# A change to a kernel

A Trainium2 kernel in raw Bass. Each change is traced through the code before it is run; then its result is given, and at the end why.

## The inputs

From the reference program:

~~~python
kernel_name = 'mk_hybrid_d1_jaxref_r8_807b40'
~~~

The reference program's inputs, by name, type and shape:

~~~text
L0_attn_a_x: float32 [2, 2048, 128]
L0_attn_a_w_qkv: float32 [128, 3072]
L0_attn_a_w_conv: float32 [16, 1, 13, 1]
L0_attn_a_w_fc: float32 [1024, 128]
L0_attn_a_b_fc: float32 [128]
L0_attn_b_W_attn: float32 [128, 384]
L0_attn_b_b_attn: float32 [384]
L0_attn_b_W_proj: float32 [128, 128]
L0_attn_b_b_proj: float32 [128]
L0_ffn_w_gate: float32 [352, 128]
L0_ffn_w_up: float32 [352, 128]
L0_ffn_w_down: float32 [128, 352]
~~~

## The kernel

This version passes the check below. Parts that the changes do not touch are left out, as marked.

~~~python
from contextlib import ExitStack
import concourse.bass as bass
from concourse import mybir
F32 = mybir.dt.float32
BF16 = mybir.dt.bfloat16
ALU = mybir.AluOpType
ACT = mybir.ActivationFunctionType
AX = mybir.AxisListType.X
P = 128
B, N = 2, 2048
NT = N // P
TILES = B * NT
H, DH, M = 16, 64, 32
SEG = N // M
HM = H * M
# ... lines 16 to 23 left out
HG = 4
U = HG * B
CH = H * DH // P
ITERS = 6
F = 352
FK = (P, P, F - 2 * P)
BLK = 16
# ... lines 31 to 43 stand in the diff
        class Signals(dict):
            def __missing__(self, name):
                self[name] = ctx.enter_context(nc.semaphore(name))
                return self[name]
        s = Signals()
        def need(eng, name, value):
            if not (isinstance(value, int) and value <= 0):
                eng.wait_ge(s[name], value)
        X = sb("X", [P, TILES, P])
        eye = sb("eye", [P, P])
        stats = sb("stats", [P, TILES, 6])
        ln = sb("ln", [P, 10, TILES])
        lnc = sb("lnc", [P, 4])
        rstd, shift = ln[:, 8, :], ln[:, 9, :]
        arena = sb("arena", [P, HG * B * NG * GRP])
        used = [0]
        def part(n):
            used[0] += n
            return arena[:, used[0] - n:used[0]]
# ... lines 63 to 71 left out
        used[0] = 0
        Q = part(2 * NQ).rearrange("p (s n) -> p s n", s=2)
        XQ = part(2 * NQ).rearrange("p (s n) -> p s n", s=2)
        QT = part(8 * P).rearrange("p (s c n) -> p s c n", s=2, c=4)
        grid = part(2 * NQ).rearrange("p (s n) -> p s n", s=2)
# ... lines 77 to 93 stand in the diff
        row = sb("row", [1, 4])
        ones = sb("ones", [1, P])
# ... lines 96 to 106 stand in the diff
        S1v, A1v = (t[0:WI, :].rearrange("p (w n) -> p w n", w=NW) for t in (S1, A1))
# ... lines 108 to 134 stand in the diff
            return psf[:, k * 512:(k + n) * 512].rearrange("p (u n) -> p u n", n=width)
        def has_x(j):
            return not isinstance(j, int) or j < TILES
        def has_h(j):
            return not isinstance(j, int) or LAG <= j <= LAST_STEP
        def later(j, k):
            return not isinstance(j, int) or j >= k
        def columns(j):
# ... lines 143 to 148 stand in the diff
            for j in range(2 * LAG):
                step(j, j % 2)
            with eng.Fori(LAG, TILES // 2 - 1) as i:
# ... lines 152 to 157 left out
        def _(sp):
            xv = x_d.rearrange("b (t p) c -> p (b t) c", p=P)
            for b in range(B):
                sp.dma_start(X[:, b * NT:(b + 1) * NT, :],
                             xv[:, b * NT:(b + 1) * NT, :]).then_inc(s[f"x_loaded{b}"], 16)
            sp.wait_ge(s["wn_zeroed"], 1)
            for j, w in enumerate((wg_d, wu_d)):
                sp.dma_start(wn[:, 3 * j * P:(3 * j + 2) * P].rearrange("p (c n) -> p c n", n=P),
# ... lines 166 to 172 stand in the diff
            sp.dma_start(wqkvT, wqkvT_d.rearrange("(c p) n -> p c n", p=P)).then_inc(s["a_loaded"], 16)
            sp.dma_start(wfc[:, :, :], wfc_d.rearrange("(c p) n -> p c n", p=P)).then_inc(s["a_loaded"], 16)
# ... lines 175 to 183 stand in the diff
                sp.wait_ge(s["ffn_x_done"], TILES + n * (k + 1))
                sp.dma_start(ov[:, n * k:n * (k + 1), :], X[:, n * k:n * (k + 1), :]).then_inc(s["stored"], 16)
            sp.wait_ge(s["stored"], 64)
        @block.gpsimd
        def _(g):
            tt = nc.gpsimd.tensor_tensor
            def quantise_back(off, mov, grd, dst, lo, hi, k, n):
                nb = (hi - lo) // BLK
                g.wait_ge(s["moved_done"], n)
                tt(out=grd[:, lo:hi], in0=mov[:, lo:hi], in1=off[:, lo:hi], op=ALU.subtract).then_inc(s["grid_done"], 1)
                g.wait_ge(s["grid_done"], n)
                tt(out=dst[:, lo:hi].rearrange("p (k j) -> p k j", j=BLK),
                   in0=grd[:, lo:hi].rearrange("p (k j) -> p k j", j=BLK),
                   in1=blk[:, 2 + k, 0:nb].unsqueeze(2).broadcast_to([P, nb, BLK]), op=ALU.mult).then_inc(s["quant_done"], 1)
# ... lines 198 to 208 left out
            for b in range(B):
                g.memset(XNT[:, b, 0:HALO], 0.0)
                g.memset(XNT[:, b, HALO + N:NPAD], 0.0)
# ... lines 212 to 222 stand in the diff
                me, m2e, mo, m2o = (stats[:, :, k] for k in (1, 2, 4, 5))
                def const(k):
                    return lnc[:, k:k + 1].broadcast_to([P, TILES])
# ... lines 226 to 230 left out
                for k, (o, i0, i1, op) in enumerate(steps):
                    need(g, "moment_step", (p * len(steps) + k) if k else 0)
                    tt(out=ln[:, o, :], in0=i0, in1=i1, op=op).then_inc(s["moment_step"], 1)
# ... lines 234 to 262 stand in the diff
        def _(a):
            act = nc.scalar.activation
            def held(name, value):
                a.wait_ge(s[name], value)
                a.nop(nofuse=True)
            for k in range(TILES // 4):
                a.wait_ge(s["xnT_done"], 4 * k + 4)
                b, t = divmod(4 * k, NT)
                act(XNT[:, b, HALO + t * P:HALO + (t + 4) * P], ps[:, k % 2, :], ACT.Copy).then_inc(s["xnT_copied"], 1)
            a.wait_ge(s["ratio_done"], 1)
            act(offset[:, 0:NWT], kv[:, 0:NWT], ACT.Abs, scale=RND).then_inc(s["abs_done"], 1)
            a.wait_ge(s["wT_done"], 1)
            act(wguT[:, :].rearrange("p (g n) -> p g n", g=2), ps[:, 2:4, 0:F], ACT.Copy)
# ... lines 276 to 282 stand in the diff
                    ACT.Copy, scale=c).then_inc(s["landmarks_copied"], 1)
            for k, (t, c) in enumerate(((G1, DH ** -0.5), (G3, 1.0))):
# ... lines 285 to 289 left out
            for k in range(2):
                a.wait_ge(s["mh_done"], k + 1)
                act(Mh[:, CH * k:CH * (k + 1), :], banks(4 + 2 * k, 2, P), ACT.Copy).then_inc(s["mh_copied"], 1)
            a.wait_ge(s["a2_shifted"], 1)
            act(a2[:, :, :], a2[:, :, :], ACT.Exp).then_inc(s["a2_exp"], 1)
            a.wait_ge(s["aT_done"], 1)
            act(aT_bd, banks(4, 2, P), ACT.Copy).then_inc(s["aT_copied"], 1)
            with a.Fori(0, ITERS) as i:
                for hf in range(2):
                    held("YT_done", 2 * i + hf + 1)
                    act(yT[:, 4 * hf:4 * hf + 4, :], banks(2 + hf, 1, P), ACT.Copy).then_inc(s["YT_copied"], 1)
                for hf in range(2):
                    held("z_done", 2 * i + hf + 1)
                    act(z[:, 4 * hf:4 * hf + 4, :], banks(hf, 1, P), ACT.Copy, scale=0.25).then_inc(s["z_copied"], 1)
# ... lines 304 to 367 left out
            def ffn(p):
                t0 = p * TILES
                def normalise(j, k):
                    if later(j, 2):
                        held("ratio_done", count(p, j) - 2)
                    act(Q[:, k, 0:P].unsqueeze(1), X[:, bass.ds(j, 1), :], ACT.Identity, scale=rstd[:, bass.ds(j, 1)],
                        bias=shift[:, bass.ds(j, 1)]).then_inc(s["x_normed"], 1)
                def step(j, k):
# ... lines 376 to 388 left out
                    if later(j, 1) and (has_x(j - 1) or has_h(j - 1)):
# ... lines 390 to 396 left out
                        act(QT[:, 1 - k, lo // P:hi // P, :], ps[:, 5 - k, lo:hi].rearrange("p (c n) -> p c n", n=P),
                            ACT.Copy).then_inc(s["qT_copied"], 1)
                    if later(j, LAG + 3):
                        held("down_done", t0 + j - LAG - 2)
                        act(X[:, bass.ds(j - LAG - 3, 1), :], ps[:, 7 - k, 0:P].unsqueeze(1),
                            ACT.Copy).then_inc(s["ffn_x_done"], 1)
                a.wait_ge(s["moment_step"], 22 * (p + 1))
# ... lines 404 to 445 stand in the diff
            tt, ts, stt = nc.vector.tensor_tensor, nc.vector.tensor_scalar, nc.vector.scalar_tensor_tensor
            reduce, copy, recip = nc.vector.tensor_reduce, nc.vector.tensor_copy, nc.vector.reciprocal
# ... lines 448 to 452 left out
            def scales(nb, k, n):
                v.wait_ge(s["absmax_done"], n)
                ts(out=blk[:, 2 + k, 0:nb], in0=blk[:, 0, 0:nb], scalar1=1.0 / 6.0, scalar2=1e-12,
                   op0=ALU.mult, op1=ALU.max).then_inc(s["scale_done"], 1)
            def reciprocals(nb, k, n):
                v.wait_ge(s["scale_done"], n)
                recip(out=blk[:, 1, 0:nb], in_=blk[:, 2 + k, 0:nb]).then_inc(s["recip_done"], 1)
            def ratios(src, rat, lo, hi, n):
                nb = (hi - lo) // BLK
                v.wait_ge(s["recip_done"], n)
                stt(out=by_block(rat, lo, hi), in0=by_block(src, lo, hi), scalar=TIE,
                    in1=blk[:, 1, 0:nb].unsqueeze(2).broadcast_to([P, nb, BLK]), op0=ALU.mult,
                    op1=ALU.mult).then_inc(s["ratio_done"], 1)
# ... lines 466 to 487 left out
            for b in range(B):
                v.wait_ge(s["xnT_copied"], NT // 4 * (b + 1))
                reduce(out=xl[:, b, :], in_=XNT[:, b, HALO:HALO + N].rearrange("p (m l) -> p m l", l=SEG),
                       axis=AX, op=ALU.add).then_inc(s["landmark_sums"], 1)
# ... lines 492 to 616 left out
            def ffn(p):
                t0 = p * TILES
                def step(j, k):
# ... lines 620 to 622 left out
                    nb = (hi - lo) // BLK
                    if has_h(j):
                        v.wait_ge(s["silu_done"], t0 + j - LAG + 1)
                        tt(out=Q[:, k, P:NQ], in0=sil, in1=ps[:, 2 * k + 1, 0:F], op=ALU.mult).then_inc(s["h_filled"], 1)
# ... lines 627 to 645 left out
                    if now:
                        reciprocals(nb, k, n)
# ... lines 648 to 737 stand in the diff
                if t % 4 == 0:
                    need(pe, "xnT_copied", k - 1)
                tp(ps[:, k % 2, (t % 4) * P:(t % 4 + 1) * P], XN[:, t, :], eye[:, :]).then_inc(s["xnT_done"], 1)
# ... lines 741 to 749 left out
            pe.wait_ge(s["landmark_sums"], B)
# ... lines 751 to 756 left out
            pe.wait_ge(s["xnT_copied"], TILES // 4)
            for r in range(2):
                for u in range(U):
# ... lines 760 to 771 stand in the diff
                last.then_inc(s["g_done"], 1)
            for k in range(2):
                for c in range(CH):
                    last = mm(banks(4 + 2 * k, 2, P)[:, c, :], wqkvT[DH * k:DH * (k + 1), 2 * CH + c, :],
                              wfc[DH * k:DH * (k + 1), c, :], start=True, stop=True)
                last.then_inc(s["mh_done"], 1)
# ... lines 778 to 787 left out
            mm(ps[:, 7, 0:1], ones[:, :], row[:, 3:4], start=True, stop=True).then_inc(s["norm_spread"], 1)
# ... lines 789 to 907 left out
            def ffn(p):
                t0 = p * TILES
                def step(j, k):
# ... lines 911 to 933 left out
                    if has_x(j):
# ... lines 935 to 937 left out
                        for g in range(2):
                            last = mm(ps[:, 2 * k + g, 0:F], QT[:, k, 0, :], wguT[:, g * F:(g + 1) * F], start=True, stop=True)
                        last.then_inc(s["up_done"], 1)
                ffn_steps(pe, step, LAST_STEP + 1)
# ... lines 942 to 1001 stand in the diff
def kernel(**inputs):
    import numpy as np
# ... lines 1004 to 1009 left out
    for t in range(KW):
        for m in range(WO):
# ... lines 1012 to 1018 stand in the diff
        "battn": w["L0_attn_b_b_attn"], "wproj": w["L0_attn_b_W_proj"], "bproj": w["L0_attn_b_b_proj"],
# ... lines 1020 to 1025 stand in the diff
    nc = bacc.Bacc("TRN2", target_bir_lowering=False, num_devices=1)
    args = {f"{k}_d": nc.dram_tensor(f"in_{k}", a.shape, mybir.dt.from_np(a.dtype), kind="ExternalInput").ap()
            for k, a in arrays.items()}
    out = nc.dram_tensor("out", _OUT, F32, kind="ExternalOutput").ap()
    build(nc, out_d=out, **args)
    r = run_bass_kernel_spmd(nc, [{f"in_{k}": a for k, a in arrays.items()}], core_ids=[0])
    return r.results[0]["out"]
~~~

## The check

Each version is built for the chip and then run in the instruction-level simulator with its race detector on. The run must end, and the outputs must be finite and agree with the reference within bounds. A version can fail by a data race, a semaphore race, a deadlock, NaN or inf, wrong values, a read of memory that it has not written, or a refusal by the build. The simulator fills memory that was never written with NaN and refuses most reads of bytes that still belong to an earlier tile. The race detector takes semaphore waits and drains, with what follows from them, as order. Queue order serves between TensorE's matmuls and transposes, except in the row-tile case below; on another engine it does not order a compute instruction's write after an earlier compute instruction's read, whatever the distance. It also counts as data races, when nothing orders them, two engines on one PSUM bank and 32-partition quadrant, reads included; two matmuls from different row tiles of one tiling mode into one bank and quadrant; and two Pool instructions in which different Q7 cores both read or both write the same 16 partitions, the cores being counted from each operand's start partition. A wait on an engine's compute instruction covers its earlier compute instructions. Most reads of SBUF or PSUM bytes last written under another tensor's name are refused, padding included.

## Change 1, to the kernel above

~~~diff
--- before.py
+++ after.py
@@ -31,13 +31,16 @@
 LAG = 4
 LAST_STEP = TILES + LAG - 1
 HB, D = 16, 8
-J = D + 1
-PIECES = ((0, 6), (6, 11), (11, 16))
+QD = 4
+QW = QD * P
+RG = 4
+HR = HB // RG
+VW = D + HR * D
 RND = 4194304.0
 RND_MIN = RND * (1.0 + 2.0 ** -7)
 TIE = 1.0 - 2.0 ** -23
 def build(nc, x_d, wqkv_d, wqkvT_d, band_d, wfc_d, bfc_d, wattn_d, battn_d, wproj_d, bproj_d,
-          wg_d, wu_d, wd_d, eye_d, scaled_eye_d, tri_d, blockmask_d, valid_d, centre_d, out_d):
+          wg_d, wu_d, wd_d, eye_d, scaled_eye_d, tri_d, blockmask_d, headones_d, rowhead_d, valid_d, centre_d, out_d):
     with ExitStack() as ctx:
         def sb(name, shape, dt=F32):
             return ctx.enter_context(nc.sbuf_tensor(name, shape, dt))
@@ -77,17 +80,17 @@
         ratio, moved, sil = part(NQ), part(NQ), part(F)
         wqkv = sb("wqkv", [P, 2 * H * DH])
         atw = wqkv[:, 0:2 * HG * P].rearrange("p (s g n) -> p s g n", s=2, g=HG)
-        wfc = sb("wfc", [P, CH, P])
         bfc = sb("bfc", [P, P])
         band = sb("band", [WI, H, WO])
         centre = sb("centre", [WI, WO])
         valid = sb("valid", [WI, NG * NW])
         xl = sb("xl", [P, B, M])
-        qbd = sb("qbd", [P, CH, B, 2 * M])
-        kbd = sb("kbd", [P, CH, B, 2 * M])
         G1 = sb("G1", [P, B, HM])
-        G3 = sb("G3", [P, B, HM])
-        Mh = sb("Mh", [P, H, P])
+        early0, early1 = sb("early0", [P, 3 * CH * P]), sb("early1", [P, 3 * CH * P])
+        qbd_in, kbd_in = (early0[:, k * CH * P:(k + 1) * CH * P].rearrange("p (c b m) -> p c b m", c=CH, b=B) for k in range(2))
+        wfc = early0[:, 2 * CH * P:].rearrange("p (c n) -> p c n", c=CH)
+        Mh = early1[:, 0:H * P].rearrange("p (h n) -> p h n", h=H)
+        G3 = early1[:, H * P:].rearrange("p (b n) -> p b n", b=B)
         a2 = sb("a2", [P, U, M])
         a2s = sb("a2s", [P, 5, U])
         small = sb("small", [P, 4])
@@ -96,11 +99,10 @@
         zT = sb("zT", [P, U, P])
         kI = sb("kI", [P, 3, P])
         g3s = sb("g3s", [P, B, P])
-        y3 = sb("y3", [P, U, P])
-        y3T = sb("y3T", [P, U, P])
+        late = sb("late", [P, 3 * U * P])
+        y3, y3T, W3 = (late[:, k * U * P:(k + 1) * U * P].rearrange("p (u c) -> p u c", u=U) for k in range(3))
         m3 = sb("m3", [P, 3, B])
         Fv = y3
-        W3 = sb("W3", [P, U, P])
         xw = sb("xw", [P, GRP + 2 * HALO])
         S1 = sb("S1", [P, NW * HM])
         A1 = sb("A1", [P, NW * HM])
@@ -108,27 +110,33 @@
         r1 = sb("r1", [WI, 4, NW * H])
         NWT = 6 * P + F
         wn, wq = S1[:, 0:NWT], A1[:, 0:NWT]
+        kv, prod = late[:, 0:NWT], late[:, NWT:2 * NWT]
         wguT = sb("wguT", [P, 2 * F])
         wdT = sb("wdT", [P, 3, P])
         offset = sb("offset", [P, NWT], BF16)
         blk = sb("blk", [P, 4, NWT // BLK])
         wattn = sb("wattn", [P, 3 * P])
-        battn = sb("battn", [P, 3 * P])
+        bias_v = sb("bias_v", [P, P])
+        bias_qk = sb("bias_qk", [P, 4])
         wproj = sb("wproj", [P, P])
-        bproj = sb("bproj", [1, P])
+        bproj = sb("bproj", [P, P])
         tri = sb("tri", [P, P])
-        bmask = sb("bmask", [P, HB * J])
-        qk = sb("qk", [P, 2, 2 * P])
-        phi = sb("phi", [P, 2, 2 * P])
-        vx = sb("vx", [P, 2, HB, J])
-        kv = sb("kv", [P, HB * J * D])
-        state = sb("state", [P, B, HB * J])
-        prod = sb("prod", [P, HB * J * D])
-        mh = Mh[:, :, :].rearrange("p h n -> p (h n)")
-        xb, xbT, qT, yb, ybT = (mh[:, k * P:(k + 1) * P] for k in range(5))
-        neg = mh[:, 5 * P:7 * P]
-        num = mh[:, 7 * P:7 * P + 2 * HB * J].rearrange("p (b h j) -> p b h j", b=2, j=J)
-        den = mh[:, 10 * P:10 * P + 2 * HB].rearrange("p (b h) -> p b h", b=2)
+        blockmask = sb("blockmask", [P, P])
+        headones = sb("headones", [P, HB])
+        rowhead = sb("rowhead", [P, HR])
+        one = sb("one", [P, 1])
+        used[0] = 0
+        xb = part(QW).rearrange("p (k c) -> p k c", c=P)
+        xbT, eq, ek, qk = (part(QW) for _ in range(4))
+        phq, phk, kcum, qn = ([part(QW) for _ in range(2)] for _ in range(4))
+        pk = [part(QW).rearrange("p (k c) -> p k c", c=P) for _ in range(2)]
+        masked = [part(HB * P).rearrange("p (h t) -> p h t", t=P) for _ in range(2)]
+        raw = part(2 * QW)
+        den, rden = (part(QD * HB).rearrange("p (k h) -> p k h", h=HB) for _ in range(2))
+        rdenB = part(QW)
+        state, ynT = ([part(P) for _ in range(2)] for _ in range(2))
+        qbd = [t[:, :].rearrange("p (h t) -> p h t", t=QW) for t in (sb("qbd0", [P, HR * QW]), sb("qbd1", [P, HR * QW]))]
+        vbd = [t[:, 0:QD * HB * VW].rearrange("p (k n) -> p k n", k=QD) for t in (early0, early1)]
         ps = ctx.enter_context(nc.psum_tensor("ps", [P, 8, 512], F32))
         psf = ps[:, :, :].rearrange("p a b -> p (a b)")
         def banks(k, n, width):
@@ -143,6 +151,8 @@
             return (0 if has_x(j) else P), (NQ if has_h(j) else P)
         def count(p, j):
             return p * (LAST_STEP + 1) + j + 2
+        def lin_states(n):
+            return n - n // NT if n > 0 else 0
         def offsets(k):
             return offset[:, k * NQ:(k + 1) * NQ]
         def ffn_steps(eng, step, last):
@@ -166,7 +176,8 @@
                              w[0:2 * P, :].rearrange("(c p) n -> p c n", p=P)).then_inc(s["ffn_loaded"], 16)
                 sp.dma_start(wn[0:FK[2], (3 * j + 2) * P:(3 * j + 3) * P], w[2 * P:F, :]).then_inc(s["ffn_loaded"], 16)
             sp.dma_start(wn[:, 6 * P:NWT], wd_d).then_inc(s["ffn_loaded"], 16)
-            for t, d in ((eye, eye_d), (kI, scaled_eye_d), (valid, valid_d), (tri, tri_d), (bmask, blockmask_d),
+            for t, d in ((eye, eye_d), (kI, scaled_eye_d), (valid, valid_d), (tri, tri_d), (blockmask, blockmask_d),
+                         (headones, headones_d), (rowhead, rowhead_d),
                          (centre, centre_d)):
                 sp.dma_start(t[tuple(slice(None) for _ in t.shape)], d).then_inc(s["consts_loaded"], 16)
             sp.dma_start(wqkv[:, :], wqkv_d[:, 0:2 * H * DH]).then_inc(s["a_loaded"], 16)
@@ -175,9 +186,11 @@
             sp.dma_start(bfc[:, :], bfc_d.rearrange("(a n) -> a n", a=1).to_broadcast([P, P])).then_inc(s["a_loaded"], 16)
             sp.dma_start(band[:, :, :], band_d).then_inc(s["a_loaded"], 16)
             sp.dma_start(wattn[:, :], wattn_d).then_inc(s["b_loaded"], 16)
-            sp.dma_start(battn[:, :], battn_d.rearrange("(a n) -> a n", a=1).to_broadcast([P, 3 * P])).then_inc(s["b_loaded"], 16)
+            for k in range(2):
+                sp.dma_start(bias_qk[:, k:k + 1], battn_d[k * P:(k + 1) * P].rearrange("(p a) -> p a", a=1)).then_inc(s["b_loaded"], 16)
+            sp.dma_start(bias_v[:, :], battn_d[2 * P:3 * P].rearrange("(a n) -> a n", a=1).to_broadcast([P, P])).then_inc(s["b_loaded"], 16)
             sp.dma_start(wproj[:, :], wproj_d).then_inc(s["b_loaded"], 16)
-            sp.dma_start(bproj[:, :], bproj_d.rearrange("(a n) -> a n", a=1)).then_inc(s["b_loaded"], 16)
+            sp.dma_start(bproj[:, :], bproj_d.rearrange("(a n) -> a n", a=1).to_broadcast([P, P])).then_inc(s["b_loaded"], 16)
             ov = out_d.rearrange("b (t p) c -> p (b t) c", p=P)
             for k in range(4):
                 n = TILES // 4
@@ -212,11 +225,10 @@
             for k, c in enumerate((32.0, P * 1e-5, -0.5, float(P) ** 0.5)):
                 g.memset(lnc[:, k:k + 1], c)
             g.memset(ones[:, :], 1.0)
-            g.memset(qbd[:, :, :, :], 0.0)
-            g.memset(kbd[:, :, :, :], 0.0)
+            g.memset(qbd_in, 0.0)
+            g.memset(kbd_in, 0.0)
             g.memset(a_bd, 0.0)
-            g.memset(state[:, :, :], 0.0)
-            g.memset(vx[:, :, :, D:J], 1.0).then_inc(s["filled"], 1)
+            g.memset(one[:, :], 1.0).then_inc(s["filled"], 1)
             g.wait_ge(s["filled"], 1)
             def layernorm_moments(p):
                 g.wait_ge(s["stats_done"], TILES * (p + 1))
@@ -234,29 +246,60 @@
             layernorm_moments(0)
             quantise_back(offset, prod, wn, wq, 0, NWT, 0, 1)
             g.wait_ge(s["a_loaded"], 16 * 5)
-            g.wait_ge(s["consts_loaded"], 16 * 6)
+            g.wait_ge(s["consts_loaded"], 16 * 8)
             tt(out=band[:, :, :], in0=band[:, :, :], in1=centre[:, :].unsqueeze(1).broadcast_to([WI, H, WO]),
                op=ALU.add).then_inc(s["band_done"], 1)
             g.wait_ge(s["xn_done"], TILES)
             tt(out=X[:, :, :], in0=X[:, :, :], in1=bfc[:, :].unsqueeze(1).broadcast_to([P, TILES, P]),
                op=ALU.add).then_inc(s["bfc_added"], 1)
+            for k, name in enumerate(("mh_done", "fv_done")):
+                g.wait_ge(s[name], 2 - k)
+                g.memset(vbd[k], 0.0).then_inc(s["vbd_zeroed"], 1)
             layernorm_moments(1)
             ffn(0)
             layernorm_moments(2)
-            def outer(n, b):
-                g.wait_ge(s["phi_done"], n + 1)
-                for k, (h0, h1) in enumerate(PIECES):
-                    need(g, "prefix_done", 3 * n - 2 + k)
-                    kk = phi[:, b, P + h0 * D:P + h1 * D].rearrange("p (h i) -> p h i", i=D)
-                    tt(out=kv[:, h0 * J * D:h1 * J * D].rearrange("p (h j i) -> p h j i", j=J, i=D),
-                       in0=kk.unsqueeze(2).broadcast_to([P, h1 - h0, J, D]),
-                       in1=vx[:, b, h0:h1, :].unsqueeze(3).broadcast_to([P, h1 - h0, J, D]),
-                       op=ALU.mult).then_inc(s["outer_done"], 1)
-            outer(0, 0)
-            outer(1, 1)
-            with g.Fori(1, NT) as i:
-                outer(2 * i, 0)
-                outer(2 * i + 1, 1)
+            def lin_norm(q):
+                need(g, "lin_xT_done", q)
+                for k in range(QD):
+                    t = q * QD + k
+                    last = nc.gpsimd.tensor_scalar(out=xb[:, k, :], in0=X[:, t, :], scalar1=rstd[:, t:t + 1],
+                                                   scalar2=shift[:, t:t + 1], op0=ALU.mult, op1=ALU.add)
+                last.then_inc(s["lin_xb_done"], 1)
+                g.wait_ge(s["lin_xb_done"], q + 1)
+                tt(out=X[:, q * QD:(q + 1) * QD, :], in0=X[:, q * QD:(q + 1) * QD, :],
+                   in1=bproj[:, :].unsqueeze(1).broadcast_to([P, QD, P]), op=ALU.add).then_inc(s["lin_bias_added"], 1)
+            def lin_cap(q, t, ready, done):
+                g.wait_ge(s[ready], q + 1)
+                nc.gpsimd.tensor_scalar(out=t, in0=t, scalar1=1.0, scalar2=0.0, op0=ALU.min, op1=ALU.max).then_inc(s[done], 1)
+            def lin_qk(q):
+                g.wait_ge(s["lin_kcum_done"], q + 1)
+                need(g, "lin_den_done", q)
+                tt(out=qk, in0=phq[q % 2], in1=kcum[q % 2], op=ALU.mult).then_inc(s["lin_qk_done"], 1)
+            def lin_select(n):
+                g.wait_ge(s["lin_raw_copied"], n + 1)
+                need(g, "lin_num_done", n - 1)
+                nc.gpsimd.affine_select(out=masked[n % 2][:, 8:16, :], in_=raw.rearrange("p (h t) -> p h t", t=P),
+                                        pattern=[[0, 8], [1, P]], compare_op=ALU.is_ge, fill=0.0, base=0,
+                                        channel_multiplier=-1).then_inc(s["lin_masked_pool"], 1)
+            g.wait_ge(s["b_loaded"], 16 * 6)
+            lin_norm(0)
+            lin_cap(0, eq, "lin_eq_done", "lin_eq_capped")
+            lin_cap(0, ek, "lin_ek_done", "lin_ek_capped")
+            lin_norm(1)
+            lin_qk(0)
+            lin_select(0)
+            for n in range(TILES):
+                q, phase = (n + 1) // QD + 1, (n + 1) % QD
+                if n + 1 < TILES:
+                    lin_select(n + 1)
+                if q < TILES // QD:
+                    if phase == 1:
+                        lin_cap(q, eq, "lin_eq_done", "lin_eq_capped")
+                        lin_cap(q, ek, "lin_ek_done", "lin_ek_capped")
+                    if phase == 2:
+                        lin_qk(q)
+                    if phase == 3 and q + 1 < TILES // QD:
+                        lin_norm(q + 1)
             layernorm_moments(3)
             ffn(1)
         @block.scalar
@@ -276,7 +319,7 @@
             act(wdT[:, 0:2, :], ps[:, 4, 0:2 * P].rearrange("p (c n) -> p c n", n=P), ACT.Copy)
             act(wdT[0:FK[2], 2, :], ps[0:FK[2], 4, 2 * P:3 * P], ACT.Copy).then_inc(s["wT_copied"], 1)
             a.wait_ge(s["filled"], 1)
-            for k, (t, c) in enumerate(((qbd, DH ** -0.5 / SEG), (kbd, 1.0 / SEG))):
+            for k, (t, c) in enumerate(((qbd_in, DH ** -0.5 / SEG), (kbd_in, 1.0 / SEG))):
                 a.wait_ge(s["landmarks_done"], k + 1)
                 act(t[0:DH, :, :, 0:M], ps[0:DH, 5 + k, :].rearrange("p (c b m) -> p c b m", b=B, m=M), ACT.Copy, scale=c)
                 act(t[DH:P, :, :, M:2 * M], ps[DH:P, 5 + k, :].rearrange("p (c b m) -> p c b m", b=B, m=M),
@@ -404,42 +447,55 @@
                 normalise(0, 0)
                 ffn_steps(a, step, LAST_STEP + 3)
             ffn(0)
-            def xbT_copy(n):
-                held("xbT_done", n + 1)
-                if not (isinstance(n, int) and n == 0):
-                    held("qkv_done", n)
-                act(xbT[:, :], ps[:, 2, 0:P], ACT.Copy).then_inc(s["xbT_copied"], 1)
-            def elu_exp(n):
-                held("neg_done", n + 1)
-                act(neg[:, :], neg[:, :], ACT.Exp).then_inc(s["neg_exp"], 1)
-            def qT_copy(n):
-                held("qT2_done", n + 1)
-                if not (isinstance(n, int) and n == 0):
-                    held("inter_done", n)
-                act(qT[:, :], ps[:, 4, 0:P], ACT.Copy).then_inc(s["qT2_copied"], 1)
-            def y_out(n, i, b):
-                held("ybT_done", n + 1)
-                act(ybT[:, :], ps[:, 4, 0:P], ACT.Copy).then_inc(s["ybT_copied"], 1)
-                held("proj_done", n + 1)
-                act(X[:, bass.ds(i + b * NT, 1), :], ps[:, 4, 0:P].unsqueeze(1), ACT.Copy).then_inc(s["lin_x_done"], 1)
-            def lin_step(n, i, b, last=False):
-                if not (last and b == 1):
-                    elu_exp(n + 1)
-                    qT_copy(n + 1)
-                if not last:
-                    xbT_copy(n + 2)
-                y_out(n, i, b)
-            xbT_copy(0)
-            elu_exp(0)
-            xbT_copy(1)
-            qT_copy(0)
-            lin_step(0, 0, 0)
-            lin_step(1, 0, 1)
-            with a.Fori(1, NT - 1) as i:
-                lin_step(2 * i, i, 0)
-                lin_step(2 * i + 1, i, 1)
-            lin_step(TILES - 2, NT - 1, 0, last=True)
-            lin_step(TILES - 1, NT - 1, 1, last=True)
+            def lin_xbT(q):
+                a.wait_ge(s["lin_xT_done"], q + 1)
+                need(a, "lin_v_done", q)
+                act(xbT, ps[:, 6, :], ACT.Copy).then_inc(s["lin_xbT_copied"], 1)
+            def lin_exps(q):
+                a.wait_ge(s["lin_q_done"], q + 1)
+                need(a, "lin_phq_done", q)
+                act(eq, ps[:, 7, :], ACT.Exp, bias=bias_qk[:, 0:1]).then_inc(s["lin_eq_done"], 1)
+                a.wait_ge(s["lin_k_done"], q + 1)
+                need(a, "lin_phk_done", q)
+                act(ek, ps[:, 6, :], ACT.Exp, bias=bias_qk[:, 1:2]).then_inc(s["lin_ek_done"], 1)
+            def lin_pk(q):
+                a.wait_ge(s["lin_pkT_done"], q + 1)
+                need(a, "lin_state_added", lin_states((q - 1) * QD))
+                act(pk[q % 2], ps[:, 6, :].rearrange("p (k c) -> p k c", c=P), ACT.Copy).then_inc(s["lin_pk_copied"], 1)
+            def lin_spread(q):
+                a.wait_ge(s["lin_rden_done"], q + 1)
+                need(a, "lin_rdenT_done", q)
+                act(rdenB.rearrange("p (k h i) -> p k h i", k=QD, i=D), rden.unsqueeze(3).broadcast_to([P, QD, HB, D]),
+                    ACT.Copy).then_inc(s["lin_rden_spread"], 1)
+            def lin_raw(n):
+                a.wait_ge(s["lin_s23_done"], n + 1)
+                need(a, "lin_masked_pool", n)
+                act(raw.rearrange("p (a n) -> p a n", a=2), ps[:, 2:4, :], ACT.Copy).then_inc(s["lin_raw_copied"], 1)
+            def lin_yT(n):
+                a.wait_ge(s["lin_num_done"], n + 1)
+                need(a, "lin_proj_done", n - 1)
+                act(ynT[n % 2], ps[:, 5, 0:P], ACT.Copy).then_inc(s["lin_yT_copied"], 1)
+            a.wait_ge(s["b_loaded"], 16 * 6)
+            lin_xbT(0)
+            lin_exps(0)
+            lin_pk(0)
+            lin_spread(0)
+            lin_raw(0)
+            lin_xbT(1)
+            for n in range(TILES):
+                q, phase = (n + 1) // QD + 1, (n + 1) % QD
+                if n + 1 < TILES:
+                    lin_raw(n + 1)
+                if q < TILES // QD:
+                    if phase == 0:
+                        lin_xbT(q)
+                    if phase == 1:
+                        lin_exps(q)
+                    if phase == 2:
+                        lin_pk(q)
+                lin_yT(n)
+                if q < TILES // QD and phase == 2:
+                    lin_spread(q)
             ffn(1)
         @block.vector
         def _(v):
@@ -648,90 +704,100 @@
                         ratios(Q[:, k, :], ratio, lo, hi, n)
                 ffn_steps(v, step, LAST_STEP + (4 if p == 0 else 1))
             ffn(0)
-            def lin_norm(n, i, b):
-                need(v, "xbT_done", n)
-                ts(out=xb[:, :].unsqueeze(1), in0=X[:, bass.ds(i + b * NT, 1), :], scalar1=rstd[:, bass.ds(i + b * NT, 1)],
-                   scalar2=shift[:, bass.ds(i + b * NT, 1)], op0=ALU.mult, op1=ALU.add).then_inc(s["xb_done"], 1)
-            def lin_bias(n, b):
-                v.wait_ge(s["qkv_done"], n + 1)
-                tt(out=qk[:, b, :], in0=ps[:, 3, 0:2 * P], in1=battn[:, 0:2 * P], op=ALU.add)
-                tt(out=vx[:, b, :, 0:D], in0=ps[:, 3, 2 * P:3 * P].rearrange("p (h j) -> p h j", j=D),
-                   in1=battn[:, 2 * P:3 * P].rearrange("p (h j) -> p h j", j=D), op=ALU.add).then_inc(s["qkv_copied"], 1)
-                v.wait_ge(s["qkv_copied"], n + 1)
-                ts(out=neg[:, :], in0=qk[:, b, :], scalar1=0.0, scalar2=None, op0=ALU.min).then_inc(s["neg_done"], 1)
-            def lin_phi(n, b):
-                v.wait_ge(s["neg_exp"], n + 1)
-                stt(out=phi[:, b, :], in0=qk[:, b, :], scalar=0.0, in1=neg[:, :], op0=ALU.max,
-                    op1=ALU.add).then_inc(s["phi_done"], 1)
-            def lin_state(n, b):
-                v.wait_ge(s["state_done"], n + 1)
-                tt(out=state[:, b, :], in0=ps[:, 6 + b, 0:HB * J], in1=bmask[:, :], op=ALU.mult).then_inc(s["state_copied"], 1)
-            def lin_products(n, b, pieces):
-                for k in pieces:
-                    h0, h1 = PIECES[k]
-                    v.wait_ge(s["prefix_done"], 3 * n + k + 1)
-                    w = (h1 - h0) * J * D
-                    q = phi[:, b, h0 * D:h1 * D].rearrange("p (h i) -> p h i", i=D)
-                    tt(out=prod[:, h0 * J * D:h1 * J * D].rearrange("p (h j i) -> p h j i", j=J, i=D),
-                       in0=ps[:, (b + k) % 2, 0:w].rearrange("p (h j i) -> p h j i", j=J, i=D),
-                       in1=q.unsqueeze(2).broadcast_to([P, h1 - h0, J, D]), op=ALU.mult).then_inc(s["prod_done"], 1)
-            def lin_normalise(n, b):
-                v.wait_ge(s["prod_done"], 3 * n + 3)
-                nb = num[:, b, :, :]
-                flat = nb.rearrange("p h j -> p (h j)")
-                reduce(out=flat, in_=prod[:, :].rearrange("p (k i) -> p k i", i=D), axis=AX,
-                       op=ALU.add).then_inc(s["intra_done"], 1)
-                v.wait_ge(s["inter_done"], n + 1)
-                v.wait_ge(s["intra_done"], n + 1)
-                tt(out=flat, in0=flat, in1=ps[:, 5, 0:HB * J], op=ALU.add).then_inc(s["num_done"], 1)
-                v.wait_ge(s["num_done"], n + 1)
-                ts(out=den[:, b, :], in0=nb[:, :, D], scalar1=1e-6, scalar2=None, op0=ALU.add).then_inc(s["den_done"], 1)
-                v.wait_ge(s["den_done"], n + 1)
-                recip(out=den[:, b, :], in_=den[:, b, :]).then_inc(s["den_recip"], 1)
-                v.wait_ge(s["den_recip"], n + 1)
-                need(v, "ybT_done", n)
-                tt(out=yb[:, :].rearrange("p (h j) -> p h j", j=D), in0=nb[:, :, 0:D],
-                   in1=den[:, b, :].unsqueeze(2).broadcast_to([P, HB, D]), op=ALU.mult).then_inc(s["yb_done"], 1)
-            def lin_stats(i, b, n):
+            def lin_phi(q):
+                v.wait_ge(s["lin_eq_capped"], q + 1)
+                need(v, "lin_qk_done", q - 1)
+                stt(out=phq[q % 2], in0=ps[:, 7, :], scalar=bias_qk[:, 2:3], in1=eq, op0=ALU.add,
+                    op1=ALU.max).then_inc(s["lin_phq_done"], 1)
+                v.wait_ge(s["lin_ek_capped"], q + 1)
+                need(v, "lin_s23_done", (q - 1) * QD)
+                stt(out=phk[q % 2], in0=ps[:, 6, :], scalar=bias_qk[:, 3:4], in1=ek, op0=ALU.add,
+                    op1=ALU.max).then_inc(s["lin_phk_done"], 1)
+            def lin_scan(q):
+                v.wait_ge(s["lin_phk_done"], q + 1)
+                need(v, "lin_qk_done", q - 1)
+                fresh = q % (NT // QD) == 0
+                if not fresh:
+                    v.wait_ge(s["lin_kcum_done"], q)
+                nc.vector.tensor_tensor_scan(out=kcum[q % 2], data0=one[:, 0:1].broadcast_to([P, QW]), data1=phk[q % 2],
+                                             initial=0.0 if fresh else kcum[1 - q % 2][:, QW - 1:QW], op0=ALU.mult,
+                                             op1=ALU.add).then_inc(s["lin_kcum_done"], 1)
+            def lin_v(q):
+                v.wait_ge(s["lin_v_done"], q + 1)
+                need(v, "lin_num_done", (q - 1) * QD)
+                need(v, "lin_state_added", lin_states((q - 1) * QD))
+                tt(out=vbd[q % 2].rearrange("p k (h w) -> p k h w", w=VW)[:, :, :, 0:D],
+                   in0=ps[:, 7, :].rearrange("p (k h j) -> p k h j", k=QD, j=D),
+                   in1=bias_v[:, :].rearrange("p (h j) -> p h j", j=D).unsqueeze(1).broadcast_to([P, QD, HB, D]),
+                   op=ALU.add).then_inc(s["lin_v_copied"], 1)
+            def lin_den(q):
+                v.wait_ge(s["lin_den_done"], q + 1)
+                ts(out=den, in0=ps[:, 7, 0:QD * HB].rearrange("p (k h) -> p k h", h=HB), scalar1=1e-6, scalar2=None,
+                   op0=ALU.add).then_inc(s["lin_den_copied"], 1)
+                v.wait_ge(s["lin_den_copied"], q + 1)
+                need(v, "lin_rden_spread", q)
+                recip(out=rden, in_=den).then_inc(s["lin_rden_done"], 1)
+            def lin_qbd(q):
+                v.wait_ge(s["lin_rdenT_done"], q + 1)
+                need(v, "lin_num_done", (q - 1) * QD)
+                tt(out=qn[q % 2], in0=ps[:, 6, :], in1=phq[q % 2], op=ALU.mult).then_inc(s["lin_qn_done"], 1)
+                v.wait_ge(s["lin_qn_done"], q + 1)
+                for h in range(HR):
+                    last = ts(out=qbd[q % 2][:, h, :], in0=qn[q % 2], scalar1=rowhead[:, h:h + 1], scalar2=None, op0=ALU.mult)
+                last.then_inc(s["lin_qbd_done"], 1)
+            def lin_mask(n):
+                v.wait_ge(s["lin_s01_done"], n + 1)
+                need(v, "lin_num_done", n - 1)
+                tt(out=masked[n % 2][:, 0:8, :], in0=psf[:, 0:2 * QW].rearrange("p (h t) -> p h t", t=P),
+                   in1=tri[:, :].unsqueeze(1).broadcast_to([P, 8, P]), op=ALU.mult).then_inc(s["lin_masked_dve"], 1)
+            def lin_state(n):
+                v.wait_ge(s["lin_state_added"], lin_states(n + 1))
+                need(v, "lin_num_done", n)
+                tt(out=state[(n + 1) % 2], in0=ps[:, 4, 0:P], in1=blockmask[:, :], op=ALU.mult).then_inc(s["lin_state_copied"], 1)
+            def lin_out(n):
+                v.wait_ge(s["lin_proj_done"], n + 1)
+                v.wait_ge(s["lin_bias_added"], n // QD + 1)
+                tt(out=X[:, n, :], in0=ps[:, 5, 0:P], in1=X[:, n, :], op=ALU.add).then_inc(s["lin_x_done"], 1)
+            def lin_stats(n):
                 v.wait_ge(s["lin_x_done"], n + 1)
-                nc.vector.bn_stats(out=stats[:, bass.ds(i + b * NT, 1), :].rearrange("p a k -> p (a k)"),
-                                   in_=X[:, bass.ds(i + b * NT, 1), :].rearrange("p a k -> p (a k)")).then_inc(s["stats_done"], 1)
-            def lin_step(n, i, b, last=False):
-                more = not (last and b == 1)
-                if not last:
-                    lin_norm(n + 2, i + 1, b)
-                if more:
-                    lin_bias(n + 1, 1 - b)
-                lin_products(n, b, (0,))
-                if more:
-                    lin_phi(n + 1, 1 - b)
-                lin_products(n, b, (1, 2))
-                lin_normalise(n, b)
-                if more:
-                    lin_state(n + 1, 1 - b)
-                if not (isinstance(n, int) and n < 2):
-                    lin_stats(i - 1, b, n - 2)
+                nc.vector.bn_stats(out=stats[:, n, :], in_=X[:, n, :]).then_inc(s["stats_done"], 1)
             v.wait_ge(s["moment_step"], 33)
-            v.wait_ge(s["b_loaded"], 16 * 4)
-            lin_norm(0, 0, 0)
-            lin_bias(0, 0)
-            lin_phi(0, 0)
-            lin_norm(1, 0, 1)
-            lin_state(0, 0)
-            lin_step(0, 0, 0)
-            lin_step(1, 0, 1)
-            with v.Fori(1, NT - 1) as i:
-                lin_step(2 * i, i, 0)
-                lin_step(2 * i + 1, i, 1)
-            lin_step(TILES - 2, NT - 1, 0, last=True)
-            lin_step(TILES - 1, NT - 1, 1, last=True)
-            lin_stats(NT - 1, 0, TILES - 2)
-            lin_stats(NT - 1, 1, TILES - 1)
+            v.wait_ge(s["b_loaded"], 16 * 6)
+            v.wait_ge(s["vbd_zeroed"], 2)
+            ts(out=bias_qk[:, 2:4], in0=bias_qk[:, 0:2], scalar1=1.0, scalar2=None, op0=ALU.add).then_inc(s["lin_bias_qk"], 1)
+            v.wait_ge(s["lin_bias_qk"], 1)
+            lin_phi(0)
+            lin_scan(0)
+            lin_v(0)
+            lin_den(0)
+            lin_qbd(0)
+            lin_mask(0)
+            for n in range(TILES):
+                q, phase = (n + 1) // QD + 1, (n + 1) % QD
+                if n > 0:
+                    lin_out(n - 1)
+                if n + 1 < TILES:
+                    lin_mask(n + 1)
+                if n > 0:
+                    lin_stats(n - 1)
+                if q < TILES // QD and phase == 3:
+                    lin_qbd(q)
+                if q < TILES // QD and phase == 1:
+                    lin_phi(q)
+                if q < TILES // QD and phase == 2:
+                    lin_scan(q)
+                    lin_v(q)
+                if (n + 1) % NT:
+                    lin_state(n)
+                if q < TILES // QD and phase == 2:
+                    lin_den(q)
+            lin_out(TILES - 1)
+            lin_stats(TILES - 1)
             ffn(1)
         @block.tensor
         def _(pe):
             mm, tp = nc.tensor.matmul, nc.tensor.transpose
-            pe.wait_ge(s["consts_loaded"], 16 * 6)
+            pe.wait_ge(s["consts_loaded"], 16 * 8)
             for t in range(TILES):
                 pe.wait_ge(s["xn_done"], t + 1)
                 k = t // 4
@@ -760,12 +826,12 @@
                     for c in (r, r + 2):
                         ch, b = 2 * (u // B) + c // 2, u % B
                         last = mm(ps[32 * c:32 * c + 32, r, u * M:(u + 1) * M],
-                                  qbd[DH * r:DH * r + DH, ch, b, M * r:M * r + M],
-                                  kbd[DH * r:DH * r + DH, ch, b, M * r:M * r + M], start=True, stop=True)
+                                  qbd_in[DH * r:DH * r + DH, ch, b, M * r:M * r + M],
+                                  kbd_in[DH * r:DH * r + DH, ch, b, M * r:M * r + M], start=True, stop=True)
             last.then_inc(s["sim2_done"], 1)
             pe.wait_ge(s["sim2_copied"], 1)
             pe.wait_ge(s["wT_copied"], 1)
-            for k, t in enumerate((kbd, qbd)):
+            for k, t in enumerate((kbd_in, qbd_in)):
                 for c in range(CH):
                     last = mm(banks(2 * k, 2, P)[:, c, :], wqkvT[:, k * CH + c, :],
                               t[:, c, :, :].rearrange("p b m -> p (b m)"), start=True, stop=True)
@@ -942,60 +1008,101 @@
             pe.wait_ge(s["att_x_done"], TILES)
             ffn(0)
             pe.wait_ge(s["ffn_x_done"], TILES)
-            def lin_front(n):
-                pe.wait_ge(s["xb_done"], n + 1)
-                tp(ps[:, 2, 0:P], xb[:, :], eye[:, :]).then_inc(s["xbT_done"], 1)
-                pe.wait_ge(s["xbT_copied"], n + 1)
-                need(pe, "qkv_copied", n)
-                mm(ps[:, 3, 0:3 * P], xbT[:, :], wattn[:, :], start=True, stop=True).then_inc(s["qkv_done"], 1)
-            def lin_mid(n, b, first=False):
-                pe.wait_ge(s["phi_done"], n + 1)
-                need(pe, "lin_x_done", n - 1)
-                tp(ps[:, 4, 0:P], phi[:, b, 0:P], eye[:, :]).then_inc(s["qT2_done"], 1)
-                pe.wait_ge(s["qT2_copied"], n + 1)
-                need(pe, "num_done", n)
-                need(pe, "state_copied", n - 1)
-                mm(ps[:, 5, 0:HB * J], qT[:, :], state[:, b, :], start=True, stop=True).then_inc(s["inter_done"], 1)
-                mm(ps[:, 6 + b, 0:HB * J], phi[:, b, P:2 * P], vx[:, b, :, :].rearrange("p h j -> p (h j)"),
-                   start=first, stop=True, skip_group_check=True).then_inc(s["state_done"], 1)
-                lin_prefix(n, b, (0, 1))
-            def lin_prefix(n, b, pieces):
-                for k in pieces:
-                    h0, h1 = PIECES[k]
-                    pe.wait_ge(s["outer_done"], 3 * n + k + 1)
-                    need(pe, "prod_done", 3 * n + k - 1)
-                    mm(ps[:, (b + k) % 2, 0:(h1 - h0) * J * D], tri[:, :], kv[:, h0 * J * D:h1 * J * D], start=True,
-                       stop=True).then_inc(s["prefix_done"], 1)
-            def lin_back(n, i, b, final=False):
-                pe.wait_ge(s["yb_done"], n + 1)
-                if final:
-                    pe.wait_ge(s["lin_x_done"], n)
-                tp(ps[:, 4, 0:P], yb[:, :], eye[:, :]).then_inc(s["ybT_done"], 1)
-                pe.wait_ge(s["ybT_copied"], n + 1)
-                mm(ps[:, 4, 0:P], ybT[:, :], wproj[:, :], start=True, stop=False)
-                mm(ps[:, 4, 0:P], ones[:, :], bproj[:, :], start=False, stop=False)
-                mm(ps[:, 4, 0:P], eye[:, :], X[:, bass.ds(i + b * NT, 1), :].rearrange("p a c -> p (a c)"), start=False,
-                   stop=True).then_inc(s["proj_done"], 1)
-            def lin_step(n, i, b, last=False, first=False):
-                if not (last and b == 1):
-                    lin_mid(n + 1, 1 - b, first)
-                if not last:
-                    lin_front(n + 2)
-                lin_back(n, i, b, final=(last and b == 1))
-                if not (last and b == 1):
-                    lin_prefix(n + 1, 1 - b, (2,))
-            pe.wait_ge(s["b_loaded"], 16 * 4)
-            lin_front(0)
-            lin_front(1)
-            lin_mid(0, 0, True)
-            lin_prefix(0, 0, (2,))
-            lin_step(0, 0, 0, first=True)
-            lin_step(1, 0, 1)
-            with pe.Fori(1, NT - 1) as i:
-                lin_step(2 * i, i, 0)
-                lin_step(2 * i + 1, i, 1)
-            lin_step(TILES - 2, NT - 1, 0, last=True)
-            lin_step(TILES - 1, NT - 1, 1, last=True)
+            def lin_transposes(q):
+                pe.wait_ge(s["lin_xb_done"], q + 1)
+                need(pe, "lin_qn_done", q)
+                for k in range(QD):
+                    last = tp(ps[:, 6, k * P:(k + 1) * P], xb[:, k, :], eye[:, :])
+                last.then_inc(s["lin_xT_done"], 1)
+            def lin_qk_mms(q):
+                pe.wait_ge(s["lin_xbT_copied"], q + 1)
+                need(pe, "lin_den_copied", q)
+                mm(ps[:, 7, :], wattn[:, 0:P], xbT, start=True, stop=True).then_inc(s["lin_q_done"], 1)
+                mm(ps[:, 6, :], wattn[:, P:2 * P], xbT, start=True, stop=True).then_inc(s["lin_k_done"], 1)
+            def lin_v_mms(q):
+                pe.wait_ge(s["lin_phq_done"], q + 1)
+                for k in range(QD):
+                    last = mm(ps[:, 7, k * P:(k + 1) * P], xbT[:, k * P:(k + 1) * P], wattn[:, 2 * P:3 * P], start=True, stop=True)
+                last.then_inc(s["lin_v_done"], 1)
+                pe.wait_ge(s["lin_phk_done"], q + 1)
+                for k in range(QD):
+                    last = tp(ps[:, 6, k * P:(k + 1) * P], phk[q % 2][:, k * P:(k + 1) * P], eye[:, :])
+                last.then_inc(s["lin_pkT_done"], 1)
+            def lin_den_mms(q):
+                pe.wait_ge(s["lin_qk_done"], q + 1)
+                pe.wait_ge(s["lin_v_copied"], q + 1)
+                for k in range(QD):
+                    last = mm(ps[:, 7, k * HB:(k + 1) * HB], qk[:, k * P:(k + 1) * P], headones[:, :], start=True, stop=True)
+                last.then_inc(s["lin_den_done"], 1)
+            def lin_rdenT(q):
+                pe.wait_ge(s["lin_rden_spread"], q + 1)
+                pe.wait_ge(s["lin_pk_copied"], q + 1)
+                for k in range(QD):
+                    last = tp(ps[:, 6, k * P:(k + 1) * P], rdenB[:, k * P:(k + 1) * P], eye[:, :])
+                last.then_inc(s["lin_rdenT_done"], 1)
+            def lin_scores(n):
+                q, k = divmod(n, QD)
+                pe.wait_ge(s["lin_qbd_done"], q + 1)
+                need(pe, "lin_masked_dve", n)
+                for r in range(RG):
+                    if r == 2:
+                        need(pe, "lin_raw_copied", n)
+                    last = mm(ps[:, r, :].rearrange("p (h t) -> p h t", t=P), phk[q % 2][32 * r:32 * r + 32, k * P:(k + 1) * P],
+                              qbd[q % 2][32 * r:32 * r + 32, :, k * P:(k + 1) * P], start=True, stop=True)
+                    if r == 1:
+                        last.then_inc(s["lin_s01_done"], 1)
+                last.then_inc(s["lin_s23_done"], 1)
+            def lin_attend(n):
+                q, k = divmod(n, QD)
+                fresh = n % NT == 0
+                need(pe, "lin_x_done", n)
+                if not fresh:
+                    pe.wait_ge(s["lin_state_copied"], lin_states(n))
+                    mm(ps[:, 5, 0:P], state[n % 2], qn[q % 2][:, k * P:(k + 1) * P], start=True, stop=False)
+                pe.wait_ge(s["lin_masked_dve"], n + 1)
+                pe.wait_ge(s["lin_masked_pool"], n + 1)
+                for j in range(HR):
+                    for r in range(RG):
+                        w = r * HR * VW + 32 * j
+                        last = mm(ps[32 * r:32 * r + 32, 5, 0:P], vbd[q % 2][:, k, w:w + 32], masked[n % 2][:, r * HR + j, :],
+                                  start=fresh and j == 0, stop=j == HR - 1, skip_group_check=True)
+                last.then_inc(s["lin_num_done"], 1)
+            def lin_state_mm(n):
+                q, k = divmod(n, QD)
+                pe.wait_ge(s["lin_pk_copied"], q + 1)
+                need(pe, "lin_state_copied", lin_states(n))
+                mm(ps[:, 4, 0:P], pk[q % 2][:, k, :], vbd[q % 2][:, k, :].rearrange("p (h w) -> p h w", w=VW)[:, :, 0:D],
+                   start=n % NT == 0, stop=True, skip_group_check=True).then_inc(s["lin_state_added"], 1)
+            def lin_proj(n):
+                pe.wait_ge(s["lin_yT_copied"], n + 1)
+                mm(ps[:, 5, 0:P], ynT[n % 2], wproj[:, :], start=True, stop=True).then_inc(s["lin_proj_done"], 1)
+            pe.wait_ge(s["b_loaded"], 16 * 6)
+            lin_transposes(0)
+            lin_qk_mms(0)
+            lin_v_mms(0)
+            lin_den_mms(0)
+            lin_rdenT(0)
+            lin_scores(0)
+            lin_transposes(1)
+            for n in range(TILES):
+                q, phase = (n + 1) // QD + 1, (n + 1) % QD
+                front = q < TILES // QD
+                if n + 1 < TILES:
+                    lin_scores(n + 1)
+                if front and phase == 0:
+                    lin_transposes(q)
+                if front and phase == 1:
+                    lin_qk_mms(q)
+                if front and phase == 2:
+                    lin_v_mms(q)
+                if front and phase == 3:
+                    lin_rdenT(q)
+                lin_attend(n)
+                if (n + 1) % NT:
+                    lin_state_mm(n)
+                if front and phase == 2:
+                    lin_den_mms(q)
+                lin_proj(n)
             pe.wait_ge(s["lin_x_done"], TILES)
             ffn(1)
 _OUT = (B, N, P)
@@ -1012,7 +1119,9 @@
             band[m + t, :, m] = taps[:, t]
     eye = np.eye(P, dtype=np.float32)
     token = np.arange(NG * NW)[None, :] * WO - HALO + np.arange(WI)[:, None]
-    blockmask = np.repeat(np.kron(np.eye(HB), np.ones((D, 1))), J, axis=1)
+    blockmask = np.kron(np.eye(HB), np.ones((D, D)))
+    headones = np.kron(np.eye(HB), np.ones((D, 1)))
+    rowhead = np.tile(np.kron(np.eye(HR), np.ones((D, 1))), (RG, 1))
     arrays = {
         "x": w["L0_attn_a_x"], "wqkv": qkv, "wqkvT": np.ascontiguousarray(qkv.T), "band": band,
         "wfc": w["L0_attn_a_w_fc"], "bfc": w["L0_attn_a_b_fc"], "wattn": w["L0_attn_b_W_attn"],
@@ -1020,6 +1129,7 @@
         "wg": w["L0_ffn_w_gate"], "wu": w["L0_ffn_w_up"], "wd": w["L0_ffn_w_down"], "eye": eye,
         "scaled_eye": np.stack([7 * eye, 15 * eye, 13 * eye], axis=1),
         "tri": np.triu(np.ones((P, P), np.float32)), "blockmask": blockmask.astype(np.float32),
+        "headones": headones.astype(np.float32), "rowhead": rowhead.astype(np.float32),
         "centre": np.eye(WI, WO, -HALO, dtype=np.float32),
         "valid": ((token >= 0) & (token < N)).astype(np.float32),
     }
~~~

### Trace

1. The hunks in order.
 - Constants: J and PIECES go. QD=4, QW=512, RG=4, HR=4 and VW=8+32=40 come.
 - Memory: wfc, qbd_in and kbd_in move into early0. Mh and G3 move into early1. y3, y3T and W3 move into late, which kv and prod now share. The linear-attention buffers move to the arena from column 0, and qbd[0..1] are new.
 - Loads: consts_loaded goes from 6 to 8 DMAs, b_loaded from 4 to 6.
 - Pool: vbd zeroing, lin_norm, lin_cap, lin_qk, lin_select.
 - ACT: xbT, exps, pk, spread, raw and yT copies.
 - DVE: phi, scan, v, den, qbd, mask, state, out, stats.
 - PE: banks 0-3 hold scores, 4 the state, 5 numerator and projection, 6 and 7 the per-quad work.
 - Host: blockmask is 128x128; headones and rowhead are new.

2. Counts. The constants are eye, kI, valid, tri, blockmask, headones, rowhead and centre: 8, and both printed waits say 16*8. The b loads are wattn, two bias_qk columns, bias_v, wproj and bproj: 6, and the waits say 16*6. Waits in left-out lines cannot be judged.

3. Does the arena hold the new parts? xb 512, four of 512, eight of 512, pk 1024, masked 4096, raw 1024, den and rden 128, rdenB 512, state and ynT 512: 13952 columns. The arena has HG*B*NG*GRP = 8*NG*GRP, and the groups must cover N=2048, so at least 16384. It fits. SBUF growth elsewhere: qbd adds 4096 columns, while kv, prod, qk, phi, vx, state, bmask and battn release about 4400. No shortage follows.

4. Does early0 still hold live data when vbd[0] is zeroed? The wait is `mh_done` at 2. PE issues the G matmuls that read kbd_in and qbd_in before the mh matmuls that read wfc, and a wait covers earlier PE work. That closes it. vbd is 4*16*40=2560 of 3072 columns. For early1 the wait is `fv_done` at 1; the lines that raise it are left out. DVE waits `vbd_zeroed` at 2 before lin_v.

5. The window algebra. `w = r * HR * VW + 32 * j` gives r*160+32j; head 4r+j has its values at r*160+40j, which is 8j inside the window. The next head begins at 40j+40, past 32j+32, and the previous one ends at 40j-32, at or below 32j for j up to 3. Each head thus lands on its own 8 output partitions with zeros around. Values agree.

6. PSUM accumulation. In lin_attend, for n not divisible by 16, the state matmul opens bank 5 with start=True over all quadrants and the column tiles add with start=False. For n=0 and n=16, j==0 opens each quadrant. The PSUM page of the Trainium skill says first_mm clears per bank and quadrant, so no quadrant destroys another. Row tiles in lin_scores go to bank r each, so two row tiles never share a bank.

7. Bank order on 6 and 7 for q=1. Transposes wait qn_done 1. ACT copies. The k matmul waits xbT_copied 2. ACT exps precede Pool's cap, which precedes DVE's phi. pkT waits phk_done 2, and rdenT waits pk_copied 2. On bank 7 the q matmul waits den_copied 1, v waits phq_done 2 and den waits v_copied 2. ACT and DVE never meet in one bank. Bank 5: yT_copied precedes proj, and lin_x_done n precedes attend(n). Bank 4: state_copied lin_states(n) precedes the next add.

8. Trips for deadlock. n=0 (q=1, phase 1): PE runs scores(1), qk_mms(1), then attend(0); ACT runs raw(1), exps(1), yT(0); Pool runs select(1) and the caps; DVE runs mask(1), phi(1), state(0). n=1: v_mms(1) waits phq_done 2, already due, and den_mms(1) comes after state_mm(1), with qk(1) fed by scan(1). n=2: rdenT, then qbd(1), then lin_norm(2) on xT_done 2. n=15: no state matmul and no lin_state; lin_states(16)=15 agrees with n=16's wait. n=30 gives q=8, so only select, raw, mask and attend remain. No cycle appears.

9. Same-engine reuse on DVE. At q=4 scan is fresh and skips `lin_kcum_done`, yet it writes kcum[0], which scan(3) read as its initial value. lin_den(3) waited lin_den_done 4, whose matmuls waited lin_qk_done 4, whose Pool op waited lin_kcum_done 4. The order exists by that chain. phk and vbd reuse is held by s23_done, num_done and state_added.

10. Pool's own reads. `lin_norm(0)` follows `layernorm_moments(2)` with only `g.wait_ge(s["b_loaded"], 16 * 6)` between, and `need(g, "lin_xT_done", 0)` emits nothing. It reads `scalar1=rstd[:, t:t + 1], scalar2=shift[:, t:t + 1]`. Who writes those, and is it waited for? They are ln rows 8 and 9, written by the eleven moment steps on Pool (22*(p+1) over two rounds, and 33 after three). The loop does `need(g, "moment_step", (p * len(steps) + k) if k else 0)` before step k, so the last wait in round 2 is for 32. The eleventh step raises the count to 33, and nothing on Pool waits for 33.

11. Could the last step write something else? The step list is left out, but the consumers of ln outside the loop are rstd and shift, and shift needs rstd; the final step must deliver one of them. The numbering leaves no line between the loop's `tt` at 233 and `layernorm_moments(0)` at 234, so there is no closing wait in the function.

12. Does another wait cover it? In the replaced code DVE did lin_norm and held `v.wait_ge(s["moment_step"], 33)`. That line stays on DVE, which is not in front of Pool's read. b_loaded comes from DMAs. ACT's wait on moment_step serves only ffn. The GPSIMD page of the Trainium skill says completion gates what waits on an instruction's semaphore and does not hold back the next Pool instruction. The partitions match core by core here, so silicon may well get it right, but the race check takes waits and drains as order, and there is neither. The Pool code printed elsewhere waits between dependent operations, for instance `grid_done` in quantise_back.

13. Remaining places: affine_select keeps t-p>=0, matching tri; the elu identity max(x+1, min(e^x,1)) holds; operands on Pool are all SBUF.

14. Weighing. Bank order, counts, values and loops close. The unordered access is Pool's lin_norm(0) reading shift, just written by Pool's eleventh moment step without a wait for 33. It holds on every schedule and comes before any other linear-attention work. The forecast is a data race, with the remaining doubt being whether queue order on Pool is accepted for a read after a write.

Verdict before the run: it fails with a data race (chance of passing: 27 in 100).

### Result

The version failed with a data race.

~~~text
RaceCondition: Single-core race (core 0)
READ(ln) without proper synchronization with prior op WRITE(ln) which is Pool instruction #130, but this READ is only synchronized with Pool instructions through #129.
Prior Instruction I-292 :  PL TensorTensor wait:S[moment_step]>=32 out=[dt.float32@ln_set+288:[[320, 128], [1, 32]]] in=[dt.float32@ln_set+96:[[320, 128], [1, 32]], dt.float32@lnc_set+2:[[4, 128], [0, 32]]] op=AluOpType.mult  update:S[moment_step]++1
Current Instruction I-294 :  PL TensorScalarPtr wait:S[b_loaded]>=96 out=[dt.float32@arena_set:[[16416, 128], [1, 128]]] in=[dt.float32@X_set:[[4096, 128], [1, 128]], dt.float32@ln_set+256:[[320, 128], [1, 1]], dt.float32@ln_set+288:[[320, 128], [1, 1]]] op0=AluOpType.mult reverse0=False op1=AluOpType.add reverse1=False apply_transpose=False is_tensor_scalar_addr=False is_scalar_tensor_tensor=False is_tensor_tensor_scan=False negate_second_output=False 
~~~

## Why change 1 failed

Another version passed the same check. Against the failing version:

~~~diff
--- before.py
+++ after.py
@@ -282,6 +282,7 @@
                                         pattern=[[0, 8], [1, P]], compare_op=ALU.is_ge, fill=0.0, base=0,
                                         channel_multiplier=-1).then_inc(s["lin_masked_pool"], 1)
             g.wait_ge(s["b_loaded"], 16 * 6)
+            g.wait_ge(s["moment_step"], 33)
             lin_norm(0)
             lin_cap(0, eq, "lin_eq_done", "lin_eq_capped")
             lin_cap(0, ek, "lin_ek_done", "lin_ek_capped")
@@ -1058,7 +1059,8 @@
                 need(pe, "lin_x_done", n)
                 if not fresh:
                     pe.wait_ge(s["lin_state_copied"], lin_states(n))
-                    mm(ps[:, 5, 0:P], state[n % 2], qn[q % 2][:, k * P:(k + 1) * P], start=True, stop=False)
+                    mm(ps[:, 5, 0:P], state[n % 2], qn[q % 2][:, k * P:(k + 1) * P], start=True, stop=False,
+                       skip_group_check=True)
                 pe.wait_ge(s["lin_masked_dve"], n + 1)
                 pe.wait_ge(s["lin_masked_pool"], n + 1)
                 for j in range(HR):
~~~

`layernorm_moments(2)` ends with I-292, which waits for 32 and writes `ln_set+288`. That is row 9 × 32 columns, the `shift` view. Its increment makes `moment_step` 33, but each step waits only for its predecessors: at p=2, k=10 that is 22+10=32, so Pool itself is ordered through #129.

The next wait, `g.wait_ge(s["b_loaded"], 16 * 6)`, is met by DMAs. `need(g, "lin_xT_done", q)` emits nothing at q=0. I-294 then reads `shift[:, t:t + 1]`, which #130 wrote, with no order between them.

In the passing kernel `lin_norm` ran on Vector, behind `v.wait_ge(s["moment_step"], 33)`. The change moved the read to Pool and left that wait on Vector.

The repair's `g.wait_ge(s["moment_step"], 33)` waits for the eleventh step's own completion, so it cures the missing order. The repair's other hunk only adds `skip_group_check=True` to the state matmul on TensorE. The message does not concern that line, and no run shows whether the failing version needed it.

The deciding rule comes from the check and the message: Pool program order is not synchronization. On a chip the case is unclear. Both operands start at partition 0, so each core reads what it wrote. The GPSIMD page warns of a different core's writes and does not say whether a core's own write has landed. Not run on a chip.

The trace in hindsight. The forecast was right, for the reported cause. Step 10 decided it: round 2's last wait is for 32, and the message shows exactly that.

Step 8 is false in "only select, raw, mask and attend remain": at n=30 `lin_scores`, `lin_state_mm`, `lin_proj`, `lin_yT`, `lin_state`, `lin_out` and `lin_stats` run too.

Step 14 is false in "comes before any other linear-attention work": Vector's `ts(out=bias_qk[:, 2:4]` does not wait for Pool's read.

Step 11 inferred the last step's target from left-out lines; the message settles it as row 9, `shift`. Step 4 left the raising of `fv_done` open, and its lines are not printed. Step 14's doubt, whether Pool queue order serves for a read after a write, is settled for this checker: it does not.

To carry over. When an operation moves to the engine that produces its input, check that a wait or an explicit drain on the new engine covers the producer's last write; a chain that only waits before each step leaves its final write uncovered on that engine.
